# A change to a kernel

A Trainium2 kernel in raw Bass. Each change is traced through the code before it is run; then its result is given, and at the end why.

## The inputs

From the reference program:

~~~python
kernel_name = 'mk_adj_preln_d2_adj_256_a7e1ba'
~~~

The reference program's inputs, by name, type and shape:

~~~text
x: float32 [8, 2048, 256]
adj: int32 [2048, 2048]
L0_gnn_Wq: float32 [256, 256]
L0_gnn_bq: float32 [256]
L0_gnn_Wk: float32 [256, 256]
L0_gnn_bk: float32 [256]
L0_gnn_Wv: float32 [256, 256]
L0_gnn_bv: float32 [256]
L0_gnn_Wo: float32 [256, 256]
L0_gnn_bo: float32 [256]
L0_gnn_gamma: float32 [256]
L0_gnn_beta: float32 [256]
L1_gnn_W: float32 [256, 256]
L1_gnn_a: float32 [128]
~~~

## The kernel

This version passes the check below. Parts that the changes do not touch are left out, as marked.

~~~python
import math
import concourse.bass as bass
from concourse import mybir
from contextlib import ExitStack
ALU = mybir.AluOpType
ACT = mybir.ActivationFunctionType
AX_X = mybir.AxisListType.X
F32 = mybir.dt.float32
F16 = mybir.dt.float16
I32 = mybir.dt.int32
U8 = mybir.dt.uint8
RMAX = bass.bass_isa.ReduceOp.max
P = 128
IW = 512
CHUNK = 256
CLIP = 10.0
EPS = 1e-5
ALPHA = 0.2
BEHIND = 2
LAG = 3
# ... lines 21 to 24 left out
def layer0(nc, x, adjT, wqT, bq, wkT, bk, wvT, bv, bv_cols, woT, bo, gamma, beta, x1):
    B, N, F = x.shape
    NT = N // P
    KT = F // P
    D = F // 4
    PAIRS = F // (2 * D)
    IB = N // IW
    NCH = N // CHUNK
    JC = CHUNK // P
    assert PAIRS == KT == 2 and 2 * D == P and JC == 2 and NT % EBUF == 0
# ... lines 35 to 41 stand in the diff
    with ExitStack() as ctx_:
        def sb(name, shape, dt):
            return ctx_.enter_context(nc.sbuf_tensor(name, shape, dt))
        def sem(name):
            return ctx_.enter_context(nc.semaphore(name))
        mask = sb("a_mask", [P, NT, N], U8)
        h = sb("a_h", [P, NT, F], F32)
        xr = sb("a_xr", [P, NT, F], F32)
        o = sb("a_o", [P, NT, F], F32)
        hT = sb("a_hT", [P, KT, N], F32)
        v = sb("a_v", [P, NT, F], F32)
        ctxT = sb("a_ctxT", [P, PAIRS, N], F32)
# ... lines 54 to 60 left out
        wv, wo = sb("a_wv", [P, KT, F], F32), sb("a_wo", [P, KT, F], F32)
        bq_c, bk_c = sb("a_bq", [P, PAIRS], F32), sb("a_bk", [P, PAIRS], F32)
        bv_r, bo_r = sb("a_bv", [P, F], F32), sb("a_bo", [P, F], F32)
        gamma_r, beta_r = sb("a_gamma", [P, F], F32), sb("a_beta", [P, F], F32)
        both = sb("a_both", [P, 2, 2, IW], F32)
        h_sum = sb("a_h_sum", [P, KT, NCH], F32)
        v_sum = sb("a_v_sum", [P, PAIRS, NCH], F32)
        bv_c, bv_lo = sb("a_bv_c", [P, PAIRS], F32), sb("a_bv_lo", [P, PAIRS], F32)
        consts = sb("a_consts", [P, 3], F32)
        minus_lo, lo_sum, half_neg = (consts[:, i:i + 1] for i in range(3))
        part = sb("a_part", [P, IW], F32)
        ident = sb("a_ident", [P, P], F32)
        ones = sb("a_ones", [P, D], F32)
        stats = sb("a_stats", [P, NT, 6], F32)
        mv = sb("a_mv", [P, NT, 2], F32)
        rstd_x, shift_x = sb("a_rstd_x", [P, NT], F32), sb("a_shift_x", [P, NT], F32)
        rstd_r, shift_r = sb("a_rstd_r", [P, NT], F32), sb("a_shift_r", [P, NT], F32)
# ... lines 78 to 84 stand in the diff
        const_ready = sem("a_const_ready")
        x_in = sem("a_x_in")
        xr_in = sem("a_xr_in")
        x1_stored = sem("a_x1_stored")
        stats_made = sem("a_stats_made")
        waited = sem("a_waited")
        mv_ready = sem("a_mv_ready")
        pool_step = sem("a_pool_step")
        rstd_ready = sem("a_rstd_ready")
        shift_ready = sem("a_shift_ready")
        kept = sem("a_kept")
        h_ready = sem("a_h_ready")
        o_ready = sem("a_o_ready")
# ... lines 98 to 103 stand in the diff
        exp_ready = sem("a_exp_ready")
        cut = sem("a_cut")
        p_ready = sem("a_p_ready")
        both_ready = sem("a_both_ready")
# ... lines 108 to 110 left out
        v_sum_made = sem("a_v_sum_made")
        bv_scaled = sem("a_bv_scaled")
        p_used = sem("a_p_used")
        ln_ready = sem("a_ln_ready")
        inverse_ready = sem("a_inverse_ready")
        chunk_free = sem("a_chunk_free")
        ctx_added = sem("a_ctx_added")
        ctx_done = sem("a_ctx_done")
        post_step = sem("a_post_step")
        out_ready = sem("a_out_ready")
        block = ctx_.enter_context(nc.Block())
        def stage(t):
            return e[:, 2 * (t % 2):2 * (t % 2) + 2, :, :].rearrange("p a b n -> p (a b n)").bitcast(I32)
        def rows_of(dram, b):
# ... lines 125 to 138 stand in the diff
            for w, src in ((wq, wqT), (wk, wkT), (wv, wvT), (wo, woT)):
                sp.dma_start(w[:], src.rearrange("(k p) n -> p k n", p=P)).then_inc(weights_in, 16)
            for c, src in ((bq_c, bq), (bk_c, bk), (bv_c, bv_cols)):
                sp.dma_start(c[:], src).then_inc(weights_in, 16)
            for r, src in ((bv_r, bv), (bo_r, bo), (gamma_r, gamma), (beta_r, beta)):
                sp.dma_start(r[:], src.rearrange("(a n) -> a n", a=1).broadcast_to([P, F])).then_inc(weights_in, 16)
# ... lines 145 to 148 left out
            def stack(g):
                sp.wait_ge(group_free, g + 4 + IB)
                for hd in range(2):
                    mine = slice(hd * D, (hd + 1) * D)
                    for dst, src in ((kh_st, k_hi), (kl_st, k_lo)):
                        sp.dma_start(dst[0:D, hd, :], src[mine, :]).then_inc(k_stacked, 16)
                        sp.dma_start(dst[D:P, hd, :], src[mine, :]).then_inc(k_stacked, 16)
                sp.wait_ge(group_free, g + 4 + 2 * IB)
                for hd in range(2):
# ... lines 158 to 177 stand in the diff
            pool.memset(ident[:], 0.0).then_inc(pool_step, 1)
            pool.memset(ones[:], 1.0).then_inc(const_ready, 1)
            pool.memset(minus_lo, -LO).then_inc(const_ready, 1)
            pool.memset(lo_sum, CHUNK * LO).then_inc(const_ready, 1)
            pool.memset(half_neg, -0.5).then_inc(pool_step, 1)
            pool.wait_ge(pool_step, 2)
            pool.affine_select(out=ident[:], in_=ident[:], compare_op=ALU.not_equal, fill=1.0, base=0,
                               pattern=[[-1, P]], channel_multiplier=1).then_inc(const_ready, 1)
            pool.wait_ge(weights_in, 176)
            def make_rstd(k, rstd):
                pool.wait_ge(mv_ready, k + 1)
                pool.sem_inc(waited, 1)
# ... lines 190 to 209 stand in the diff
            def make_o(t):
                nc.scalar.activation(o[:, t, :], xr[:, t, :], ACT.Relu, bias=shift_r[:, t:t + 1],
                                     scale=rstd_r[:, t:t + 1]).then_inc(o_ready, 1)
            def high_halves(first, pr):
                for g in range(G_QK):
                    to, bias = ((k_hi, bk_c), (q_hi, bq_c))[g // IB]
# ... lines 216 to 227 stand in the diff
                nc.scalar.activation(slot, slot, ACT.Relu, bias=minus_lo).then_inc(cut, 1)
# ... lines 229 to 235 stand in the diff
                t0, c0 = b * T_B + pr * T_PR, b * C_B + pr * C_PR
                def block_of(ib, first):
                    for jt in range(NT):
                        at = t0 + ib * T_IB + jt
                        act.wait_ge(scores_ready, at + 1)
                        act.wait_ge(p_used, at + 1)
                        if jt % JC == 0:
                            act.wait_ge(both_ready, c0 + ib * C_IB + jt // JC + 1)
                        nc.scalar.activation(e[:, jt % EBUF, :, :], sc[:, 2 * (jt % 2):2 * (jt % 2) + 2, :],
                                             ACT.Exp, scale=float(D) ** -0.5).then_inc(exp_ready, 1)
                        if not (first and jt == 0):
                            cut_low(at - 1, (jt - 1) % NT)
                        if first and pr == 1:
# ... lines 249 to 256 stand in the diff
                    if nxt:
                        act.wait_ge(shift_ready, b + 2)
                block_of(0, True)
# ... lines 260 to 267 stand in the diff
                act.wait_ge(x1_stored, 16 * b + 16)
                attend(b, 1, nxt)
                if nxt:
                    high_halves(g_qk_next(b), 0)
                    scale_v_sums(b + 1)
# ... lines 273 to 276 left out
            high_halves(G_TR, 0)
# ... lines 278 to 281 left out
            with act.Fori(0, B - 1) as b:
                batch(b, True)
            batch(B - 1, False)
        @block.vector
        def _(dve):
# ... lines 287 to 292 stand in the diff
            def aggregate(k):
                dve.wait_ge(stats_made, (k + 1) * NT)
                dve.sem_inc(waited, 1)
                for t in range(NT):
                    last = nc.vector.bn_aggr(mv[:, t, :], stats[:, t, :])
                last.then_inc(mv_ready, 1)
            def make_shift(k):
                dve.wait_ge(rstd_ready, k + 1)
                nc.vector.scalar_tensor_tensor(shift_x[:], mv[:, :, 0], -1.0, rstd_x[:], ALU.mult,
                                               ALU.mult).then_inc(shift_ready, 1)
# ... lines 303 to 305 left out
            def move_hT(first):
                for g in range(G_TR):
                    dve.wait_ge(group_ready, first + g + 1)
                    nc.vector.tensor_copy(hT[:, g % KT, (g // KT) * IW:(g // KT + 1) * IW],
                                          sc[:, g % 4, :]).then_inc(group_free, 1)
            def low_half(first, g, pr, halves):
                hi, lo, bias = ((k_hi, k_lo, bk_c), (q_hi, q_lo, bq_c))[g // IB]
                cols = slice((g % IB) * IW, (g % IB + 1) * IW)
                dve.wait_ge(hi_ready, halves + g + 1)
                nc.vector.scalar_tensor_tensor(lo[:, cols], sc[:, g % 4, :], bias[:, pr:pr + 1],
                                               hi[:, cols], ALU.add, ALU.subtract).then_inc(group_free, 1)
            def move_v(first, g):
# ... lines 318 to 325 stand in the diff
                slot = e[:, jt % EBUF, :, :]
                dve.wait_ge(cut, at + 1)
                nc.vector.scalar_tensor_tensor(slot, slot, HI - LO, spread(mask[:, jt, bass.ds(ib * IW, IW)], 2),
                                               ALU.min, ALU.mult).then_inc(p_ready, 1)
            def add_tiles(at, done, jt):
                dve.wait_ge(p_ready, at + 1)
                dve.wait_ge(den_made, done + 1)
                nc.vector.tensor_tensor(both[:, (jt // JC) % 2, :, :], e[:, (jt - 1) % EBUF, :, :], e[:, jt % EBUF, :, :],
                                        ALU.add).then_inc(both_ready, 1)
            def normalise(done, pr, c, cols, fresh):
                dve.wait_ge(inverse_ready, done + 1)
                nc.vector.scalar_tensor_tensor(part[:], num[:, c % 2, :], v_sum[:, pr, c:c + 1],
                                               part[:], ALU.add, ALU.mult).then_inc(chunk_free, 1)
                dve.wait_ge(chunk_free, done + 3)
                if fresh:
# ... lines 341 to 349 stand in the diff
                            cols = ctxT[:, pr, bass.ds((ib if c >= 0 else ib - 1) * IW, IW)]
                            normalise(c0 + ib * C_IB + c, pr, c % NCH, cols, c == 0)
# ... lines 352 to 424 stand in the diff
            aggregate(0)
            make_shift(0)
            dve.wait_ge(shift_ready, 1)
# ... lines 428 to 430 left out
                nc.vector.tensor_scalar(mask[:, t, :], stage(t), 0.0, None, ALU.not_equal).then_inc(mask_built, 1)
            dve.wait_ge(weights_in, 176)
            move_hT(0)
# ... lines 434 to 445 stand in the diff
            pe.sem_inc(p_used, EBUF)
            pe.sem_inc(den_made, 2)
            def group(g):
                pe.wait_ge(group_free, g + 1)
            def transpose_h(first, tiles):
                for g in range(G_TR):
                    group(first + g)
                    pe.wait_ge(h_ready, tiles + 4 * (g // KT) + 4)
                    for k in range(4):
                        t = 4 * (g // KT) + k
                        last = nc.tensor.transpose(sc[:, g % 4, k * P:(k + 1) * P],
                                                   h[:, t, (g % KT) * P:(g % KT + 1) * P], ident[:])
                    last.then_inc(group_ready, 1)
            def project_qk(first, pr):
                for g in range(G_QK):
                    group(first + g)
                    w = (wk, wq)[g // IB]
                    for kt in range(KT):
                        last = nc.tensor.matmul(sc[:, g % 4, :], w[:, kt, pr * P:(pr + 1) * P],
                                                hT[:, kt, (g % IB) * IW:(g % IB + 1) * IW],
                                                start=(kt == 0), stop=(kt == KT - 1))
                    last.then_inc(group_ready, 1)
            def project_v(first):
                for g in range(G_V):
                    group(first + g)
                    for k in range(2):
                        t = 2 * g + k
                        for kt in range(KT):
# ... lines 474 to 488 stand in the diff
                    out = sc[:, 2 * (jt % 2) + hd, :]
                    q = q_st[:, hd, bass.ds(ib * IW, IW)]
                    nc.tensor.matmul(out, kh_st[:, hd, rows], q, start=True, stop=False)
                    last = nc.tensor.matmul(out, kl_st[:, hd, rows], q, start=False, stop=True)
                last.then_inc(scores_ready, 1)
            def sum_v(b):
# ... lines 495 to 501 stand in the diff
                c = (jt // JC) % 2
                if jt % JC == 0:
                    pe.wait_ge(chunk_free, done + 1)
                pe.wait_ge(p_ready, at + 1)
                for hd in range(2):
                    last = nc.tensor.matmul(num[hd * D:(hd + 1) * D, c, :],
                                            v[:, jt, pr * P + hd * D:pr * P + (hd + 1) * D],
                                            e[:, jt % EBUF, hd, :], start=(jt % JC == 0), stop=(jt % JC == JC - 1))
# ... lines 510 to 520 stand in the diff
                score(0, 0)
                score(0, 1)
                if pr == 0:
                    pe.wait_ge(v_sum_made, b + 1)
                def follow(ib, jt, first):
                    chunk = c0 + ib * C_IB + jt // JC
                    if jt % JC == 0 and not first:
                        sum_weights(chunk - 1, (jt // JC - 1) % NCH)
                    apply(t0 + ib * T_IB + jt, chunk, jt % NT, pr)
                def block_of(ib, first, last):
                    for jt in range(NT):
                        if jt + 2 < NT or not last:
                            pe.wait_ge(exp_ready, t0 + ib * T_IB + jt + 1)
# ... lines 534 to 539 stand in the diff
                block_of(IB - 1, False, True)
# ... lines 541 to 570 stand in the diff
    HEADS = F // D
    HW = 2 * IW
    FX = F + 2 * HEADS
    NH = KT * N // HW
    TB = NH * NT
    PB = 4
    TK = IW // P
    G_TR, G_PJ = KT * NT // 4, NT
    G_PREP = G_TR + G_PJ + 2
# ... lines 580 to 593 left out
    with ExitStack() as ctx_:
        def sb(name, shape, dt):
            return ctx_.enter_context(nc.sbuf_tensor(name, shape, dt))
        def sem(name):
            return ctx_.enter_context(nc.semaphore(name))
# ... lines 599 to 601 left out
        hT = sb("b_hT", [P, KT, N], F32)
# ... lines 603 to 606 left out
        xr = sb("b_xr", [P, 2, 2 * TK, P], F32)
# ... lines 608 to 614 left out
        ident = sb("b_ident", [P, P], F32)
        ones = sb("b_ones", [P, 32], F32)
# ... lines 617 to 628 left out
        mv = sb("b_mv", [P, NT, 2], F32)
# ... lines 630 to 632 left out
        den = ctx_.enter_context(nc.psum_tensor("b_den", [P, 2, IW], F32))
        pj = ctx_.enter_context(nc.psum_tensor("b_pj", [P, 2, IW], F32))
# ... lines 635 to 643 left out
        x_in = sem("b_x_in")
# ... lines 645 to 647 left out
        waited = sem("b_waited")
        mv_ready = sem("b_mv_ready")
        rstd_ready = sem("b_rstd_ready")
        shift_ready = sem("b_shift_ready")
        h_ready = sem("b_h_ready")
# ... lines 653 to 673 left out
        out_ready = sem("b_out_ready")
# ... lines 675 to 693 left out
        def rows_of(dram, b):
            return dram[bass.ds(b, 1), :, :].rearrange("a (t p) f -> p (a t) f", p=P)
        def part_of(dram, b, n):
            rows = dram[bass.ds(b, 1), (n % 2) * HW:(n % 2 + 1) * HW, (n // 2) * P:(n // 2 + 1) * P]
            return rows.rearrange("a (t p) f -> p (a t) f", p=P)
        @block.sync
        def _(sp):
            sp.dma_start(hv[:], rows_of(x1, 0)).then_inc(x_in, 16)
            sp.dma_start(wx[:, :, 0:F], w.rearrange("(k p) n -> p k n", p=P)).then_inc(weights_in, 16)
            sp.dma_start(a_r[:], a.rearrange("(a n) -> a n", a=1).broadcast_to([P, 2 * D])).then_inc(weights_in, 16)
# ... lines 704 to 707 left out
            def rows_out(b):
                sp.wait_ge(prep_free, b * G_PREP + ROWS + 1)
                sp.sem_inc(waited, 1)
                sp.dma_start(s_dram, s_rows[:]).then_inc(s_out, 16)
                sp.wait_ge(s_out, 16 * b + 16)
                sp.sem_inc(waited, 1)
# ... lines 714 to 717 left out
            def load_part(b, n, first):
                if not (first and n < 2):
                    sp.wait_ge(out_stored[n % 2], 16 * (2 * b + n // 2))
                    sp.sem_inc(waited, 1)
                sp.dma_start(xr[:, n % 2, :, :], part_of(x1, b, n)).then_inc(xr_in[n % 2], 16)
            def store_part(b, n):
                sp.wait_ge(out_ready, b * NH + n + 1)
                sp.sem_inc(waited, 1)
                sp.dma_start(part_of(out, b, n), xr[:, n % 2, :, :]).then_inc(out_stored[n % 2], 16)
            def batch(b, first, nxt):
                load_part(b, 0, first)
                if not first:
                    sp.wait_ge(p_ready, b * TB)
                    sp.sem_inc(waited, 1)
                spread_s(b, (2, 3))
                if nxt:
                    sp.wait_ge(u_ready[1], b + 1)
                    sp.sem_inc(waited, 1)
                    sp.dma_start(hv[:], rows_of(x1, b + 1)).then_inc(x_in, 16)
                if not first:
                    store_part(b - 1, 3)
                load_part(b, 1, first)
                store_part(b, 0)
                load_part(b, 2, first)
                store_part(b, 1)
                load_part(b, 3, first)
                if nxt:
                    for hd in (2, 3):
                        sp.wait_ge(s_in[hd], 16 * b + 16)
                        sp.sem_inc(waited, 1)
                    rows_out(b + 1)
                    sp.wait_ge(p_ready, b * TB + TB // 2)
                    sp.sem_inc(waited, 1)
                    spread_s(b + 1, (0, 1))
                store_part(b, 2)
# ... lines 753 to 756 left out
            for k in range(2):
                sp.wait_ge(out_stored[k], 16 * B * NH // 2)
        @block.gpsimd
        def _(pool):
            pool.memset(ident[:], 0.0).then_inc(pool_step, 1)
            pool.memset(half_neg[:], -0.5).then_inc(pool_step, 1)
            pool.memset(ones[:], 1.0).then_inc(const_ready, 1)
# ... lines 764 to 767 left out
            with pool.Fori(0, B) as b:
                pool.wait_ge(mv_ready, b + 1)
# ... lines 770 to 777 left out
        def _(act):
            nc.scalar.preload_act_table_set("natural_log_exp_and_others")
            def make_h(b):
                act.wait_ge(shift_ready, b + 1)
                for t in range(NT):
                    nc.scalar.activation(hv[:, t, :], hv[:, t, :], ACT.Relu, bias=shift[:, t:t + 1],
                                         scale=rstd[:, t:t + 1]).then_inc(h_ready, 1)
# ... lines 785 to 796 left out
            def make_gq(b):
                act.wait_ge(tops_scaled, b + 1)
                for hd in range(HEADS):
                    d = sd[:, :, HEADS + hd]
                    nc.scalar.activation(g[:, hd, :], d, ACT.Exp, bias=top_g[:, hd:hd + 1], scale=ALPHA)
                    last = nc.scalar.activation(q_next[:, hd, :], d, ACT.Exp, bias=top_q[:, hd:hd + 1],
                                                scale=1.0 - ALPHA)
# ... lines 804 to 817 left out
            def batch(b, first, nxt):
                at = bank_of(first, nxt)
                def move(k0, k1):
                    if nxt:
                        for k in range(k0, k1):
                            move_group(b + 1, k, at[("prep", k)])
                if not first:
                    copy_sums(b - 1, 3)
                make_r(b, (2, 3))
                if not first:
                    exp_neg(b - 1, 3)
                copy_sums(b, 0)
                exp_neg(b, 0)
                if nxt:
                    make_h(b + 1)
                copy_sums(b, 1)
                move(0, 6)
                exp_neg(b, 1)
                move(6, G_TR + G_PJ)
                copy_sums(b, 2)
                move(ROWS, ROWS + 1)
                if nxt:
                    make_gq(b + 1)
                    move(MEAN, MEAN + 1)
                exp_neg(b, 2)
                if nxt:
                    make_r(b + 1, (0, 1))
# ... lines 845 to 853 left out
        def _(dve):
            def stats_of(t):
                nc.vector.bn_stats(stats[:, t, :], hv[:, t, :]).then_inc(stats_made, 1)
            def aggregate(b):
                dve.wait_ge(stats_made, (b + 1) * NT)
                dve.sem_inc(waited, 1)
                for t in range(NT):
                    last = nc.vector.bn_aggr(mv[:, t, :], stats[:, t, :])
                last.then_inc(mv_ready, 1)
# ... lines 863 to 883 left out
            def weigh(b, n, jt):
                dve.wait_ge(p_used, b * TB + n * NT + jt + 1)
                cols = slice((n % 2) * HW, (n % 2 + 1) * HW)
                for k in range(2):
                    hd = 2 * (n // 2) + k
                    last = nc.vector.scalar_tensor_tensor(p[:, jt % PB, k, :], r[:, hd, cols], q[:, hd, jt:jt + 1],
                                                          mask[:, jt, cols], ALU.max, ALU.mult)
                last.then_inc(p_ready, 1)
            def finish_sums(b, n, banks):
# ... lines 893 to 897 left out
                for ib in range(2):
                    dve.wait_ge(end_ready, m * G_END + 2 + ib)
                    scale = rz[:, :, :, ib].rearrange("p k (a z) -> p k a z", z=1).broadcast_to([P, TK, 2, D])
# ... lines 901 to 905 left out
            def finish_elu(b, n):
# ... lines 907 to 911 left out
                part = xr[:, n % 2, :, :]
                nc.vector.scalar_tensor_tensor(part, y[:], -1.0, part, ALU.add, ALU.add).then_inc(out_ready, 1)
            def batch(b, first, nxt):
                at = bank_of(first, nxt)
                if not first:
                    dve.wait_ge(p_ready, b * TB)
                nc.vector.tensor_copy(q[:], q_next[:]).then_inc(q_taken, 1)
                dve.wait_ge(q_taken, b + 1)
                for n in range(NH):
                    if n % 2 == 0:
                        dve.wait_ge(r_ready, b * HEADS + n + 2)
                    for jt in range(NT):
                        weigh(b, n, jt)
                        i = n * NT + jt
                        if i in (4, 5):
                            make_u(b, i - 2)
                        if jt == 6 and not (first and n == 0):
                            bb, nn = (b, n - 1) if n else (b - 1, 3)
                            finish_sums(bb, nn, [at[("end", n - 1, k)] for k in range(G_END)])
                        if jt == 9 and not (first and n == 0):
                            finish_elu(*((b, n - 1) if n else (b - 1, 3)))
                        if nxt:
                            if 10 <= i < 10 + NT:
                                if i == 10:
                                    dve.wait_ge(x_in, 16 * b + 32)
                                stats_of(i - 10)
                            if i == 26:
                                aggregate(b + 1)
                            if i == 28:
                                make_shift(b + 1)
                            if i == 49:
                                take_s(b + 1)
                            if i == 50:
                                scale_top(b + 1)
                            if i in (52, 53):
                                make_u(b + 1, i - 52)
# ... lines 948 to 984 left out
        def _(pe):
# ... lines 986 to 1009 left out
            def finish(b, n, k, bank):
                pe.wait_ge(sums_copied, 2 * (b * NH + n) + min(k, 1) + 1)
                src = den_s[:, n % 2, :] if k == 0 else num_s[:, n % 2, k - 1, :]
                for i in range(TK):
                    last = nc.tensor.transpose(pj[:, bank, i * P:(i + 1) * P], src[:, i * P:(i + 1) * P], ident[:])
                last.then_inc(end_ready, 1)
# ... lines 1016 to 1019 left out
            def batch(b, first, nxt):
# ... lines 1021 to 1026 left out
                done = 0
                for n in range(NH):
                    s, pr = n % 2, n // 2
                    m = b * NH + n
                    rows = (n % 2) * HW
# ... lines 1032 to 1101 left out
def kernel(**inputs):
# ... lines 1103 to 1108 left out
    def put(name, a):
        a = _np.ascontiguousarray(a)
        arrays[name] = a
        return nc.dram_tensor(name, a.shape, _mybir.dt.from_np(a.dtype), kind="ExternalInput").ap()
    x = _np.asarray(inputs["x"])
    B, N, F = x.shape
# ... lines 1115 to 1122 left out
    x1 = nc.dram_tensor("x1", (B, N, F), f32, kind="Internal").ap()
# ... lines 1124 to 1129 left out
~~~

## The check

Each version is built for the chip and then run in the instruction-level simulator with its race detector on. The run must end, and the outputs must be finite and agree with the reference within bounds. A version can fail by a data race, a semaphore race, a deadlock, NaN or inf, wrong values, a read of memory that it has not written, or a refusal by the build. The simulator fills memory that was never written with NaN and refuses most reads of bytes that still belong to an earlier tile. The race detector takes semaphore waits and drains, with what follows from them, as order. Queue order serves between TensorE's matmuls and transposes, except in the row-tile case below; on another engine it does not order a compute instruction's write after an earlier compute instruction's read, whatever the distance. It also counts as data races, when nothing orders them, two engines on one PSUM bank and 32-partition quadrant, reads included; two matmuls from different row tiles of one tiling mode into one bank and quadrant; and two Pool instructions in which different Q7 cores both read or both write the same 16 partitions, the cores being counted from each operand's start partition. A wait on an engine's compute instruction covers its earlier compute instructions. Most reads of SBUF or PSUM bytes last written under another tensor's name are refused, padding included.

## Change 1, to the kernel above

~~~diff
--- before.py
+++ after.py
@@ -35,7 +35,8 @@
     LO, HI = math.exp(-CLIP), math.exp(CLIP)
     G_TR, G_V, G_QK, G_WO = KT * NT // 4, NT // 2, 2 * IB, NT // 2
     G_FIRST = G_TR + G_QK + G_V
-    G_B = G_QK + G_TR + G_WO + G_QK + G_V
+    G_B = G_QK + G_QK + G_V
+    J_B = G_WO + G_TR
     T_IB, T_PR, T_B = NT, IB * NT, PAIRS * IB * NT
     C_IB, C_PR, C_B = NCH, IB * NCH, PAIRS * IB * NCH
     S_K, S_Q = 8 * 16, 4 * 16
@@ -78,7 +79,8 @@
         rstd_o = sb("a_rstd_o", [P, NT], F32)
         sc = ctx_.enter_context(nc.psum_tensor("a_sc", [P, 4, IW], F32))
         num = ctx_.enter_context(nc.psum_tensor("a_num", [P, 2, IW], F32))
-        den = ctx_.enter_context(nc.psum_tensor("a_den", [P, 2, IW], F32))
+        den = ctx_.enter_context(nc.psum_tensor("a_den", [P, IW], F32))
+        pj = ctx_.enter_context(nc.psum_tensor("a_pj", [P, IW], F32))
         weights_in = sem("a_weights_in")
         adj_in = [sem("a_adj_in0"), sem("a_adj_in1")]
         mask_built = sem("a_mask_built")
@@ -98,6 +100,8 @@
         bias_added = sem("a_bias_added")
         group_ready = sem("a_group_ready")
         group_free = sem("a_group_free")
+        behind_ready = sem("a_behind_ready")
+        behind_free = sem("a_behind_free")
         hi_ready = sem("a_hi_ready")
         k_stacked, q_stacked = sem("a_k_stacked"), sem("a_q_stacked")
         scores_ready = sem("a_scores_ready")
@@ -125,14 +129,14 @@
             return dram[bass.ds(b, 1), :, :].rearrange("a (t p) f -> p (a t) f", p=P)
         def g_qk1(b):
             return b * G_B + G_FIRST
-        def g_tr_next(b):
+        def g_qk_next(b):
             return b * G_B + G_FIRST + G_QK
-        def g_wo(b, nxt):
-            return b * G_B + G_FIRST + G_QK + (G_TR if nxt else 0)
-        def g_qk_next(b):
-            return b * G_B + G_FIRST + G_QK + G_TR + G_WO
         def g_v_next(b):
-            return b * G_B + G_FIRST + G_QK + G_TR + G_WO + G_QK
+            return b * G_B + G_FIRST + G_QK + G_QK
+        def j_wo(b):
+            return b * J_B - G_WO
+        def j_tr(b, first):
+            return 0 if first else b * J_B
         @block.sync
         def _(sp):
             sp.dma_start(h[:], rows_of(x, 0)).then_inc(x_in, 16)
@@ -158,20 +162,31 @@
                     mine = slice(hd * D, (hd + 1) * D)
                     sp.dma_start(q_st[0:D, hd, :], q_hi[mine, :]).then_inc(q_stacked, 16)
                     sp.dma_start(q_st[D:P, hd, :], q_lo[mine, :]).then_inc(q_stacked, 16)
-            def batch(b, nxt):
+            def store(b):
+                sp.wait_ge(out_ready, b + 1)
+                sp.sem_inc(waited, 1)
+                sp.dma_start(rows_of(x1, b), o[:]).then_inc(x1_stored, 16)
+            def batch(b, first, nxt):
+                if nxt:
+                    if first:
+                        sp.wait_ge(group_free, G_TR + 4)
+                    else:
+                        sp.wait_ge(behind_free, j_wo(b) + 1)
+                        sp.sem_inc(waited, 1)
+                    sp.dma_start(h[:], rows_of(x, b + 1)).then_inc(x_in, 16)
+                if not first:
+                    store(b - 1)
                 sp.dma_start(xr[:], rows_of(x, b)).then_inc(xr_in, 16)
-                if nxt:
-                    sp.dma_start(h[:], rows_of(x, b + 1)).then_inc(x_in, 16)
                 stack(g_qk1(b))
                 if nxt:
                     stack(g_qk_next(b))
-                sp.wait_ge(out_ready, b + 1)
-                sp.dma_start(rows_of(x1, b), o[:]).then_inc(x1_stored, 16)
             sp.sem_inc(x1_stored, 16)
             stack(G_TR)
-            with sp.Fori(0, B - 1) as b:
-                batch(b, True)
-            batch(B - 1, False)
+            batch(0, True, True)
+            with sp.Fori(1, B - 1) as b:
+                batch(b, False, True)
+            batch(B - 1, False, False)
+            store(B - 1)
             sp.wait_ge(x1_stored, 16 * (B + 1))
         @block.gpsimd
         def _(pool):
@@ -190,20 +205,24 @@
                 nc.gpsimd.tensor_scalar(rstd[:], mv[:, :, 1], EPS, None, ALU.add).then_inc(pool_step, 1)
                 pool.wait_ge(pool_step, k + 3)
                 nc.gpsimd.tensor_tensor(rstd[:], rstd[:], half_neg.broadcast_to([P, NT]), ALU.pow).then_inc(rstd_ready, 1)
-            def batch(b, nxt):
+            def batch(b, first, nxt):
+                if not first:
+                    make_rstd(2 * b, rstd_o)
                 if nxt:
                     make_rstd(2 * b + 1, rstd_x)
                 pool.wait_ge(o_ready, (b + 1) * NT)
                 nc.gpsimd.tensor_tensor(o[:], o[:], spread(bo_r[:], NT), ALU.add).then_inc(bias_added, 1)
                 nc.gpsimd.tensor_tensor(xr[:], xr[:], spread(beta_r[:], NT), ALU.add).then_inc(bias_added, 1)
-                make_rstd(2 * b + (2 if nxt else 1), rstd_o)
             make_rstd(0, rstd_x)
-            with pool.Fori(0, B - 1) as b:
-                batch(b, True)
-            batch(B - 1, False)
+            batch(0, True, True)
+            with pool.Fori(1, B - 1) as b:
+                batch(b, False, True)
+            batch(B - 1, False, False)
+            make_rstd(2 * B - 1, rstd_o)
         @block.scalar
         def _(act):
             nc.scalar.preload_act_table_set("natural_log_exp_and_others")
+            act.sem_inc(ln_ready, 1)
             def make_h(t):
                 nc.scalar.activation(h[:, t, :], h[:, t, :], ACT.Relu, bias=shift_x[:, t:t + 1],
                                      scale=rstd_x[:, t:t + 1]).then_inc(h_ready, 1)
@@ -216,12 +235,12 @@
                     act.wait_ge(group_ready, first + g + 1)
                     nc.scalar.activation(to[:, (g % IB) * IW:(g % IB + 1) * IW], sc[:, g % 4, :], ACT.Identity,
                                          bias=bias[:, pr:pr + 1]).then_inc(hi_ready, 1)
-            def invert(done, c):
+            def invert(done):
                 act.wait_ge(den_made, done + 3)
-                nc.scalar.activation(den[:, c, :], den[:, c, :], ACT.Ln, bias=lo_sum).then_inc(ln_ready, 1)
-                act.wait_ge(ln_ready, done + 1)
                 act.wait_ge(ctx_added, done + 1)
-                nc.scalar.activation(part[:], den[:, c, :], ACT.Exp, scale=-1.0).then_inc(inverse_ready, 1)
+                nc.scalar.activation(part[:], den[:], ACT.Ln, bias=lo_sum).then_inc(ln_ready, 1)
+                act.wait_ge(ln_ready, done + 2)
+                nc.scalar.activation(part[:], part[:], ACT.Exp, scale=-1.0).then_inc(inverse_ready, 1)
             def cut_low(at, jt):
                 slot = e[:, jt % EBUF, :, :]
                 act.wait_ge(exp_ready, at + 1)
@@ -229,7 +248,7 @@
             def scale_v_sums(b):
                 act.wait_ge(v_sum_ready, b + 1)
                 for pr in range(PAIRS):
-                    last = nc.scalar.activation(v_sum[:, pr, :], den[:, 0, pr * NCH:(pr + 1) * NCH], ACT.Identity,
+                    last = nc.scalar.activation(v_sum[:, pr, :], den[:, pr * NCH:(pr + 1) * NCH], ACT.Identity,
                                                 bias=bv_lo[:, pr:pr + 1], scale=LO)
                 last.then_inc(v_sum_made, 1)
             def attend(b, pr, nxt):
@@ -249,8 +268,8 @@
                             if nxt:
                                 make_h(jt)
                             make_o(jt)
-                        if jt % JC == 0 and not (first and jt < LAG * JC):
-                            invert(c0 + ib * C_IB + jt // JC - LAG, (jt // JC - LAG) % 2)
+                        if jt % JC == 1 and not (first and jt < 2 * JC):
+                            invert(c0 + ib * C_IB + jt // JC - 2)
                 if pr == 1:
                     act.wait_ge(xr_in, 16 * b + 16)
                     act.wait_ge(kept, b + 1)
@@ -260,8 +279,8 @@
                 with act.Fori(1, IB) as ib:
                     block_of(ib, False)
                 cut_low(t0 + T_PR - 1, NT - 1)
-                for c in range(LAG):
-                    invert(c0 + C_PR - LAG + c, (NCH - LAG + c) % 2)
+                for c in range(2):
+                    invert(c0 + C_PR - 2 + c)
             def batch(b, nxt):
                 attend(b, 0, nxt)
                 high_halves(g_qk1(b), 1)
@@ -287,6 +306,7 @@
             dve.sem_inc(group_free, 4)
             dve.sem_inc(chunk_free, 2)
             dve.sem_inc(ctx_added, 1)
+            dve.sem_inc(behind_free, 1)
             dve.sem_inc(both_ready, EBUF // JC)
             def stats_of(src, t):
                 nc.vector.bn_stats(stats[:, t, :], src[:, t, :]).then_inc(stats_made, 1)
@@ -318,8 +338,7 @@
                 dve.wait_ge(group_ready, first + g + 1)
                 nc.vector.tensor_tensor(v[:, 2 * g:2 * g + 2, :], sc[:, g % 4, :].rearrange("p (a f) -> p a f", a=2),
                                         spread(bv_r[:], 2), ALU.add).then_inc(group_free, 1)
-            def sum_h(b, first):
-                dve.wait_ge(group_free, first + G_TR + 4)
+            def sum_h():
                 nc.vector.reduce_sum(h_sum[:], hT[:].rearrange("p k (c n) -> p k c n", c=NCH),
                                      axis=AX_X).then_inc(h_summed, 1)
             def weigh(at, ib, jt):
@@ -341,9 +360,29 @@
                     nc.vector.tensor_copy(cols, part[:]).then_inc(ctx_added, 1)
                 else:
                     nc.vector.tensor_tensor(cols, cols, part[:], ALU.add).then_inc(ctx_added, 1)
-            def attend(b, pr, nxt):
+            def add_context(b, g, j):
+                dve.wait_ge(behind_ready, j + 1)
+                rows = o[:, 2 * g:2 * g + 2, :]
+                nc.vector.tensor_tensor(rows, pj[:].rearrange("p (a f) -> p a f", a=2), rows,
+                                        ALU.add).then_inc(behind_free, 1)
+            def stats_of_o(g, j):
+                dve.wait_ge(behind_free, j + 2)
+                stats_of(o, 2 * g)
+                stats_of(o, 2 * g + 1)
+            def move_hT_group(g, j):
+                dve.wait_ge(behind_ready, j + 1)
+                nc.vector.tensor_copy(hT[:, g % KT, (g // KT) * IW:(g // KT + 1) * IW], pj[:]).then_inc(behind_free, 1)
+            def centre(t):
+                nc.vector.scalar_tensor_tensor(o[:, t, :], o[:, t, :], mv[:, t, 0:1], gamma_r[:], ALU.subtract,
+                                               ALU.mult).then_inc(post_step, 1)
+            def finish(b, t):
+                dve.wait_ge(post_step, b * NT + t + 1)
+                return nc.vector.scalar_tensor_tensor(o[:, t, :], o[:, t, :], rstd_o[:, t:t + 1], xr[:, t, :],
+                                                      ALU.mult, ALU.add)
+            def attend(b, pr, first_b, nxt):
                 t0, c0 = b * T_B + pr * T_PR, b * C_B + pr * C_PR
-                def block_of(ib, first):
+                end_last = pr == 0 and not first_b
+                def block_of(ib, first, last):
                     for jt in range(NT):
                         if jt % JC == 0 and not (first and jt < LAG * JC):
                             c = jt // JC - LAG
@@ -352,73 +391,66 @@
                         weigh(t0 + ib * T_IB + jt, ib, jt)
                         if jt % JC == JC - 1:
                             add_tiles(t0 + ib * T_IB + jt, c0 + ib * C_IB + jt // JC, jt)
-                        if first and pr == 0 and nxt:
+                        if first and end_last:
+                            if jt < G_WO:
+                                add_context(b - 1, jt, j_wo(b) + jt)
+                            if 1 <= jt <= G_WO:
+                                stats_of_o(jt - 1, j_wo(b) + jt - 1)
+                            if jt == G_WO + 1:
+                                aggregate(2 * b)
+                            if jt == G_WO + 2:
+                                dve.wait_ge(mv_ready, 2 * b + 1)
+                            if jt >= G_WO + 2:
+                                for t in range(3 * (jt - G_WO - 2), min(3 * (jt - G_WO - 1), NT)):
+                                    centre(t)
+                        if last and pr == 0 and nxt:
                             if jt == 0:
                                 dve.wait_ge(x_in, 16 * b + 32)
                             stats_of(h, jt)
-                if pr == 0:
-                    dve.wait_ge(v_sum_made, b + 1)
-                block_of(0, True)
+                        if last and pr == 1 and nxt and jt < G_TR:
+                            move_hT_group(jt, j_tr(b, first_b) + jt)
+                block_of(0, True, False)
+                if end_last:
+                    dve.wait_ge(rstd_ready, 2 * b + 1)
+                    for t in range(NT):
+                        last = finish(b - 1, t)
+                    last.then_inc(out_ready, 1)
+                with dve.Fori(1, IB - 1) as ib:
+                    block_of(ib, False, False)
+                block_of(IB - 1, False, True)
                 if pr == 0 and nxt:
                     aggregate(2 * b + 1)
-                with dve.Fori(1, IB) as ib:
-                    block_of(ib, False)
                 for c in range(NCH - LAG, NCH):
                     normalise(c0 + C_PR - NCH + c, pr, c, ctxT[:, pr, N - IW:N], False)
                 if pr == 0 and nxt:
                     make_shift(2 * b + 1)
-            def centre(t):
-                nc.vector.scalar_tensor_tensor(o[:, t, :], o[:, t, :], mv[:, t, 0:1], gamma_r[:], ALU.subtract,
-                                               ALU.mult).then_inc(post_step, 1)
-            def finish(t):
-                return nc.vector.scalar_tensor_tensor(o[:, t, :], o[:, t, :], rstd_o[:, t:t + 1], xr[:, t, :],
-                                                      ALU.mult, ALU.add)
-            def batch(b, nxt):
-                attend(b, 0, nxt)
+            def batch(b, first, nxt):
+                dve.wait_ge(v_sum_made, b + 1)
+                attend(b, 0, first, nxt)
                 for g in range(G_QK):
                     low_half(g_qk1(b), g, 1, (2 * b + 1) * G_QK)
-                attend(b, 1, nxt)
+                attend(b, 1, first, nxt)
                 nc.vector.drain().then_inc(ctx_done, 1)
-                if nxt:
-                    dve.wait_ge(h_ready, (b + 2) * NT)
-                    move_hT(g_tr_next(b))
-                dve.wait_ge(bias_added, 2 * b + 2)
-                for g in range(G_WO):
-                    dve.wait_ge(group_ready, g_wo(b, nxt) + g + 1)
-                    rows = o[:, 2 * g:2 * g + 2, :]
-                    nc.vector.tensor_tensor(rows, sc[:, g % 4, :].rearrange("p (a f) -> p a f", a=2), rows,
-                                            ALU.add).then_inc(group_free, 1)
-                    if g:
-                        dve.wait_ge(group_free, g_wo(b, nxt) + g + 4)
-                        stats_of(o, 2 * g - 2)
-                        stats_of(o, 2 * g - 1)
-                dve.wait_ge(group_free, g_wo(b, nxt) + G_WO + 4)
-                stats_of(o, NT - 2)
-                stats_of(o, NT - 1)
-                k = 2 * b + (2 if nxt else 1)
-                aggregate(k)
-                dve.wait_ge(mv_ready, k + 1)
                 if nxt:
                     keep()
                     for g in range(G_QK):
                         low_half(g_qk_next(b), g, 0, (2 * b + 2) * G_QK)
-                        centre(2 * g)
-                        centre(2 * g + 1)
-                    sum_h(b + 1, g_tr_next(b))
-                    dve.wait_ge(rstd_ready, k + 1)
+                    dve.wait_ge(behind_free, j_wo(b + 1) + 1)
+                    sum_h()
                     for g in range(G_V):
                         move_v(g_v_next(b), g)
-                        dve.wait_ge(post_step, b * NT + 2 * g + 2)
-                        finish(2 * g)
-                        last = finish(2 * g + 1)
                 else:
+                    for g in range(G_WO):
+                        add_context(b, g, j_wo(b + 1) - G_TR + g)
+                        stats_of_o(g, j_wo(b + 1) - G_TR + g)
+                    aggregate(2 * b + 1)
+                    dve.wait_ge(mv_ready, 2 * b + 2)
                     for t in range(NT):
                         centre(t)
-                    dve.wait_ge(rstd_ready, k + 1)
+                    dve.wait_ge(rstd_ready, 2 * b + 2)
                     for t in range(NT):
-                        dve.wait_ge(post_step, b * NT + t + 1)
-                        last = finish(t)
-                last.then_inc(out_ready, 1)
+                        last = finish(b, t)
+                    last.then_inc(out_ready, 1)
             dve.wait_ge(x_in, 16)
             for t in range(NT):
                 stats_of(h, t)
@@ -434,12 +466,14 @@
             for g in range(G_QK):
                 low_half(G_TR, g, 0, 0)
             nc.vector.tensor_scalar(bv_lo[:], bv_c[:], CHUNK * LO, None, ALU.mult).then_inc(bv_scaled, 1)
-            sum_h(0, 0)
+            dve.wait_ge(group_free, G_TR + 4)
+            sum_h()
             for g in range(G_V):
                 move_v(G_TR + G_QK, g)
-            with dve.Fori(0, B - 1) as b:
-                batch(b, True)
-            batch(B - 1, False)
+            batch(0, True, True)
+            with dve.Fori(1, B - 1) as b:
+                batch(b, False, True)
+            batch(B - 1, False, False)
         @block.tensor
         def _(pe):
             pe.wait_ge(const_ready, 4)
@@ -474,15 +508,20 @@
                             last = nc.tensor.matmul(sc[:, g % 4, k * F:(k + 1) * F], hT[:, kt, t * P:(t + 1) * P],
                                                     wv[:, kt, :], start=(kt == 0), stop=(kt == KT - 1))
                     last.then_inc(group_ready, 1)
-            def project_context(first):
-                for g in range(G_WO):
-                    group(first + g)
-                    for k in range(2):
-                        t = 2 * g + k
-                        for pr in range(PAIRS):
-                            last = nc.tensor.matmul(sc[:, g % 4, k * F:(k + 1) * F], ctxT[:, pr, t * P:(t + 1) * P],
-                                                    wo[:, pr, :], start=(pr == 0), stop=(pr == PAIRS - 1))
-                    last.then_inc(group_ready, 1)
+            def project_context(g, j):
+                pe.wait_ge(behind_free, j + 1)
+                for k in range(2):
+                    t = 2 * g + k
+                    for pr in range(PAIRS):
+                        last = nc.tensor.matmul(pj[:, k * F:(k + 1) * F], ctxT[:, pr, t * P:(t + 1) * P],
+                                                wo[:, pr, :], start=(pr == 0), stop=(pr == PAIRS - 1))
+                last.then_inc(behind_ready, 1)
+            def transpose_next(g, j):
+                pe.wait_ge(behind_free, j + 1)
+                for k in range(4):
+                    last = nc.tensor.transpose(pj[:, k * P:(k + 1) * P],
+                                               h[:, 4 * (g // KT) + k, (g % KT) * P:(g % KT + 1) * P], ident[:])
+                last.then_inc(behind_ready, 1)
             def score(ib, jt):
                 rows = slice(jt * P, (jt + 1) * P)
                 for hd in range(2):
@@ -495,7 +534,7 @@
                 pe.wait_ge(h_summed, b + 1)
                 for pr in range(PAIRS):
                     for kt in range(KT):
-                        last = nc.tensor.matmul(den[:, 0, pr * NCH:(pr + 1) * NCH], wv[:, kt, pr * P:(pr + 1) * P],
+                        last = nc.tensor.matmul(den[:, pr * NCH:(pr + 1) * NCH], wv[:, kt, pr * P:(pr + 1) * P],
                                                 h_sum[:, kt, :], start=(kt == 0), stop=(kt == KT - 1))
                 last.then_inc(v_sum_ready, 1)
             def apply(at, done, jt, pr):
@@ -510,11 +549,12 @@
                 last.then_inc(p_used, 1)
             def sum_weights(done, c):
                 pe.wait_ge(both_ready, done + 1 + EBUF // JC)
+                pe.wait_ge(ln_ready, done + 1)
                 for hd in range(2):
-                    last = nc.tensor.matmul(den[hd * D:(hd + 1) * D, c % 2, :], ones[:], both[:, c % 2, hd, :],
+                    last = nc.tensor.matmul(den[hd * D:(hd + 1) * D, :], ones[:], both[:, c % 2, hd, :],
                                             start=True, stop=True)
                 last.then_inc(den_made, 1)
-            def attend(b, pr):
+            def attend(b, pr, first_b, nxt):
                 t0, c0 = b * T_B + pr * T_PR, b * C_B + pr * C_PR
                 pe.wait_ge(k_stacked, (b * PAIRS + pr + 1) * S_K)
                 pe.wait_ge(q_stacked, (b * PAIRS + pr + 1) * S_Q)
@@ -534,6 +574,10 @@
                             score(ib + (jt + 2) // NT, (jt + 2) % NT)
                         if not (first and jt < BEHIND):
                             follow(ib, jt - BEHIND, first and jt == BEHIND)
+                        if first and pr == 0 and not first_b and jt < G_WO:
+                            project_context(jt, j_wo(b) + jt)
+                        if last and pr == 1 and nxt and jt < G_TR:
+                            transpose_next(jt, j_tr(b, first_b) + jt)
                 block_of(0, True, False)
                 with pe.Fori(1, IB - 1) as ib:
                     block_of(ib, False, False)
@@ -541,30 +585,33 @@
                 for k in range(BEHIND):
                     follow(IB, k - BEHIND, False)
                 sum_weights(c0 + C_PR - 1, NCH - 1)
-            def batch(b, nxt):
+            def batch(b, first, nxt):
                 pe.wait_ge(group_free, g_qk1(b) + 4)
-                attend(b, 0)
+                attend(b, 0, first, nxt)
                 project_qk(g_qk1(b), 1)
                 pe.wait_ge(group_free, g_qk1(b) + G_QK + 4)
-                attend(b, 1)
                 if nxt:
-                    transpose_h(g_tr_next(b), (b + 1) * NT)
-                pe.wait_ge(ctx_done, b + 1)
-                project_context(g_wo(b, nxt))
+                    pe.wait_ge(h_ready, (b + 2) * NT)
+                attend(b, 1, first, nxt)
                 if nxt:
-                    pe.wait_ge(group_free, g_tr_next(b) + G_TR + 4)
+                    pe.wait_ge(behind_free, j_wo(b + 1) + 1)
                     project_qk(g_qk_next(b), 0)
                     project_v(g_v_next(b))
                     sum_v(b + 1)
+                pe.wait_ge(ctx_done, b + 1)
+                if not nxt:
+                    for g in range(G_WO):
+                        project_context(g, j_wo(b + 1) - G_TR + g)
             transpose_h(0, 0)
             pe.wait_ge(weights_in, 176)
             pe.wait_ge(group_free, G_TR + 4)
             project_qk(G_TR, 0)
             project_v(G_TR + G_QK)
             sum_v(0)
-            with pe.Fori(0, B - 1) as b:
-                batch(b, True)
-            batch(B - 1, False)
+            batch(0, True, True)
+            with pe.Fori(1, B - 1) as b:
+                batch(b, False, True)
+            batch(B - 1, False, False)
 def layer1(nc, x1, adjT, w, a, s_dram, out):
     B, N, F = x1.shape
     NT, KT, D = N // P, F // P, F // 4
~~~

### Trace

1. The diff in order.
- Constants: `G_B` loses `G_TR` and `G_WO`; `J_B = G_WO + G_TR` counts groups on a new stream.
- PSUM: `den` shrinks to one bank `[P, IW]`; `pj` `[P, IW]` is new.
- Semaphores `behind_ready`, `behind_free` are new; the index helpers `j_wo`, `j_tr` are new.
- SP: `store(b-1)` moves into batch b; the `h` load waits on `behind_free`.
- Pool: `make_rstd(2*b, rstd_o)` moves to the start of the next batch.
- ACT: `ln_ready` is seeded with 1; `invert` writes Ln into `part`; its lag falls from 3 to 2.
- DVE: `add_context`, `stats_of_o`, `centre` and `finish` of batch b-1 run inside `attend(b, 0)`; `move_hT_group` runs in the last block of `attend(b, 1)`. The old tail goes.
- PE: `project_context` and `transpose_next` write `pj`; `sum_weights` waits on `ln_ready`.

2. Sizes. Layer 1's four parts per batch (`store_part(b - 1, 3)`) give `NH = 4`, so N = 2048, NT = 16, IB = 4, NCH = 8 and G_TR = G_WO = G_QK = G_V = 8. PSUM holds sc 4 + num 2 + den 1 + pj 1 = 8 banks, which fits exactly. J_B = 16.

3. Does the `pj` stream count right? `dve.sem_inc(behind_free, 1)` seeds 1, and PE's group j waits for j+1. Batch 0 transposes use j = 0..7 (`j_tr(0, True) = 0`). Batch 1 has `j_wo(1) = 8`, so contexts use 8..15 and transposes 16..23. Batch 2 contexts start at 24. In the last batch, the tail uses `j_wo(B) - G_TR = 16B - 16`, directly after contexts ending at 16(B-1)-1. No gap, no overlap, and each bank reuse waits for DVE's evacuation.

4. Can the interleaving deadlock? In block 0, PE issues context jt after `exp_ready` jt+1 and after `follow(jt-2)`; DVE takes it after `weigh(jt)`. `cut_low(jt)` follows ACT's exp jt+1, whose scores PE issued at trip jt-1. That does not need context jt+1, so no cycle. SP loads the next `h` before waiting in `store(b-1)`, and `out_ready` needs no later SP work. Pool's `make_rstd(2b)` waits `mv_ready` 2b+1, which DVE makes before aggregate 2b+1. The order agrees.

5. `invert` and `den`. Chunk `done` is Ln-ed after `den_made` done+3 (seed 2) and after `ctx_added` done+1 frees `part`; `ln_ready` then becomes done+2, which the Exp awaits. PE's next `sum_weights(done+1)` waits done+2, hence for that Ln's read of `den`. `sum_v` is covered by `h_summed`, after DVE saw the last `inverse_ready`. Single-bank `den` is ordered.

6. `ctxT`. The first overwrite in batch b is `normalise` at jt = 6 of block 0, on tokens 0..511. Contexts 0 and 1 read those tokens; DVE waited for their `behind_ready` at jt = 0 and 1. Contexts 2..7 read later columns, first rewritten in block 1. PE's `ctx_done` wait at the end of batch b-1 covers the values. Ordered.

7. Statistics. `stats_of_o` waits `behind_free` j+2, which is add j's own increment. `centre` follows `mv_ready` 2b+1, covering the `bn_stats` reads. Trips jt = 10..15 give t = 0-2, 3-5, 6-8, 9-11, 12-14, 15: all sixteen. `mv` is not overwritten before `finish` has seen each `post_step` and `rstd_ready`. This closes.

8. Which waits left with the removed DVE tail? One is `dve.wait_ge(bias_added, 2 * b + 2)`. It followed two Pool instructions: `nc.gpsimd.tensor_tensor(o[:], o[:], spread(bo_r[:], NT), ALU.add)` and the beta add on `xr`. No added DVE line names `bias_added`. Is either use otherwise ordered?

9. For `xr`: `finish(b-1, t)` comes after `dve.wait_ge(rstd_ready, 2 * b + 1)`. That increment comes from Pool's `make_rstd(2*b, rstd_o)`, placed after both adds of batch b-1 in Pool's program. A wait on an engine's compute instruction covers its earlier compute instructions, so `xr` is ordered.

10. For `o`: `add_context(b-1, g, j)` does `tensor_tensor(rows, pj..., rows, ALU.add)`, reading and writing `o`. Its only wait is `behind_ready` j+1, from PE. PE's `project_context` waits `behind_free` (DVE), with `ctx_done` (DVE) before it; its surrounding waits are on DVE, ACT and SP stacking semaphores.

Could Pool reach DVE by another path? After both adds of batch b-1, Pool's next instructions are `make_rstd(2*b)`. That waits `mv_ready` 2b+1, raised by `aggregate(2*b)` at jt = 9, after all eight `add_context` calls. The preceding Pool increment, `rstd_ready` for 2b-1+1 = 2b, belongs to `make_rstd(2(b-1)+1)` and precedes the `o` add. Thus no Pool increment that follows the add can have been awaited.

11. Other listeners to `bias_added`? The printed SP `store` waits `out_ready`; ACT's `make_o` waits `x1_stored`, both downstream of `finish`. `keep()` takes no batch argument, so its hidden lines cannot carry the per-batch threshold. Hidden ACT lines 273-276 are not shown; no printed line waits for the add. ACT's `o_ready` orders Pool after ACT, not DVE after Pool.

In numbers, batch 0: ACT makes `o` in the first block of `attend(0, 1)`, and Pool starts its add at `o_ready` 16. In batch 1, DVE at jt = 0 reads and rewrites `o[:, 0:2, :]` on `behind_ready` 9, with `bias_added` never consulted. The last batch has the same gap in its `else` branch.

12. Effect. On a usual schedule Pool has probably finished by then, so values could come out right; the Trainium skill's overview nevertheless says the engines are independent and only semaphores tie them together. Between two engines such as Pool and DVE the check's detector takes only waits and drains, with what follows from them, as order, and `nc.vector.drain()` covers only DVE. Pool's write and DVE's read-modify-write of the same `o` bytes remain unordered on every schedule.

13. Weighing: the new PSUM stream, `den`, `ctxT`, statistics and slot counts close. The lost `bias_added` wait leaves `o` open between Pool and DVE from batch 1 on. The forecast is a data race on `a_o`.

Verdict before the run: it fails with a data race (chance of passing: 8 in 100).

### Result

The version deadlocked.

~~~text
DeadlockException: Deadlock detected!
simulate(): machine quiescent with 9 timeline(s) still parked — deadlock:
  Core 0: ACT waits for PE, PE waits for ACT.
  The program has branches, so an instruction said to be still to come may never run.
  Core 0: ACT is stuck at I-788 (EventSemaphore, just before kernel.py:263): a_scores_ready (Sem125) is 64 and must be >= 65. PE I-5969 (Matmult, kernel.py:531) would add 1, but comes 4 instructions after I-5965, where PE is stuck; 239 more instructions would add to it.
  Core 0: PE is stuck at I-5965 (EventSemaphore, just before kernel.py:530): a_h_ready (Sem115) is 16 and must be >= 32. ACT I-790 (Activation, kernel.py:227) would add 1, but comes 2 instructions after I-788, where ACT is stuck; 15 more instructions would add to it.
  Core 0: SP is stuck at I-127 (DMACopy, kernel.py:158): a_group_free (Sem119) is 36 and must be >= 40. DVE I-2862 (TensorScalarPtr, kernel.py:335) would add 1, but comes 196 instructions after I-2464, where DVE is stuck; 47 more instructions would add to it.
  Core 0: DVE is stuck at I-2464 (TensorScalarPtr, kernel.py:347): a_cut (Sem127) is 64 and must be >= 65. ACT I-373 (Activation, kernel.py:247) adds 1 on each pass of its loop, and ACT is stuck in that loop at I-788; 127 more instructions would add to it.
  Core 0: PL is stuck at I-257 (TensorTen
~~~

## Trying a fix

ACT is parked before score 65, the first of `attend(0, 1)`: `a_scores_ready` is 64 after `attend(0, 0)`'s IB * NT = 64 tiles. PE is parked at `a_h_ready`, 16 against (0 + 2) * 16 = 32. The change put `pe.wait_ge(h_ready, (b + 2) * NT)` before `attend(b, 1, first, nxt)`, but ACT's `make_h(jt)` runs inside that call's first block, after each `scores_ready` wait. Each engine waits for the other; DVE (`a_cut` 64) and SP follow. The wait must cover `transpose_next`, used only in the last block, so directly before that block it orders `h` and lets block 0 supply its sixteen increments. Separately, step 10's lost `bias_added` wait would leave `o` racing; `add_context` gets it back at its first group, in both callers.

~~~diff
--- before.py
+++ after.py
@@ -362,4 +362,6 @@
                     nc.vector.tensor_tensor(cols, cols, part[:], ALU.add).then_inc(ctx_added, 1)
             def add_context(b, g, j):
+                if g == 0:
+                    dve.wait_ge(bias_added, 2 * b + 2)
                 dve.wait_ge(behind_ready, j + 1)
                 rows = o[:, 2 * g:2 * g + 2, :]
@@ -582,4 +584,6 @@
                 with pe.Fori(1, IB - 1) as ib:
                     block_of(ib, False, False)
+                if pr == 1 and nxt:
+                    pe.wait_ge(h_ready, (b + 2) * NT)
                 block_of(IB - 1, False, True)
                 for k in range(BEHIND):
@@ -591,6 +595,4 @@
                 project_qk(g_qk1(b), 1)
                 pe.wait_ge(group_free, g_qk1(b) + G_QK + 4)
-                if nxt:
-                    pe.wait_ge(h_ready, (b + 2) * NT)
                 attend(b, 1, first, nxt)
                 if nxt:
~~~

PE now issues the scores of blocks 0 to 2 before asking for `h_ready`, and ACT raises it in block 0, so the cycle is gone. The `bias_added` threshold is 2b for batch b-1 and 2b + 2 in the last tail; Pool needs only `o_ready` from the same batch's ACT work, so it adds no cycle. No memory or semaphore is added. The remaining risk is another race that the early deadlock hid, perhaps through left-out lines. Chance of passing: 82 in 100.

The patched version passed the check.

The run confirms that the moved `h_ready` wait ends the deadlock and that no further fault shows; the patched version was not run on a chip. It cures the cycle and keeps the new schedule. The `bias_added` hunk, not run alone, restores the removed threshold, which also counts the beta add on `xr` that `o` does not need. "Pool needs only `o_ready`" is false: `make_rstd` first waits for `mv_ready`, which DVE has raised by then.

## Why change 1 failed

The rule that decides comes from the code and the message: a wait cannot be met by an increment that depends on the waiter's later instructions.

In the passing kernel the transposes came after `attend(b, 1)` and needed all of `make_h` only there. PE's score instructions were then never behind an `h_ready` wait that they had to feed.

A chip would hang too: the Trainium skill's page on debugging hangs lists unsatisfiable semaphore waits as a cause.

The trace in hindsight. No step visited `pe.wait_ge(h_ready, (b + 2) * NT)`. Step 1 omits it from its PE line. Step 4 asks "Can the interleaving deadlock?" and tries only block 0's context groups, SP and Pool, then concludes "The order agrees"; the wait ahead of `attend(b, 1)` is not among what it tries. Finding where ACT calls `make_h(jt)` and comparing the two thresholds would have shown the cycle. Step 13 therefore ranked a batch 1 fault first, although batch 0 never ends.

Steps 8 to 12, on the lost `bias_added` wait, likely name a second real fault: printed code gives Pool's `o` add no order before `add_context`, and the patched version restores it with `dve.wait_ge(bias_added, 2 * b + 2)` at group 0. No run showed that race: the failing version deadlocked in batch 0, and the patched version already had the wait. Steps 2, 3 and 5 to 7 recount correctly.

To carry over. When a change moves a wait ahead of a phase, find who makes its last increment and check that this engine does not need, directly or through another engine, the waiter's own output from inside that phase. Put the first trip's semaphore values into both waits.
